# A change to a kernel

A Trainium2 kernel in raw Bass. Each change is traced through the code before it is run; then its result is given, and at the end why.

## The inputs

From the reference program:

~~~python
kernel_name = 'mk_decoder_preln_d4_seqx_r8_7e2dc1'
~~~

The reference program's inputs, by name, type and shape:

~~~text
x: float32 [4, 256, 128]
ctx_1024: float32 [4, 256, 128]
itok_BxS_0_511: int32 [4, 256]
L0_attn_W_Q: float32 [8, 128, 16]
L0_attn_W_K: float32 [8, 128, 16]
L0_attn_W_V: float32 [8, 128, 16]
L0_attn_W_G: float32 [128, 128]
L0_attn_W_O: float32 [128, 128]
L0_attn_gn_weight: float32 [128]
L0_attn_gn_bias: float32 [128]
L0_xattn_w_q: float32 [128, 128]
L0_xattn_w_kv: float32 [128, 16]
L0_xattn_w_concat: float32 [128, 128]
L0_ffn_router_w: float32 [16, 128]
L0_ffn_gate_up_proj: float32 [16, 128, 256]
L0_ffn_down_proj: float32 [16, 128, 128]
L0_ffn_shared_gate_w: float32 [512, 128]
L0_ffn_shared_up_w: float32 [512, 128]
L0_ffn_shared_down_w: float32 [128, 512]
L1_attn_q: float32 [128]
L1_attn_k: float32 [128]
L1_attn_log_decay: float32 [16]
L1_attn_norm_weight: float32 [128]
L1_attn_o_w: float32 [128, 128]
L1_xattn_w_kv_comp: float32 [128, 32]
L1_xattn_w_q_down: float32 [128, 48]
L1_xattn_w_q_up: float32 [48, 1024]
L1_xattn_w_q_rope: float32 [48, 1024]
L1_xattn_w_k_up: float32 [32, 1024]
L1_xattn_w_k_rope: float32 [32, 64]
L1_xattn_w_v_up: float32 [32, 1024]
L1_xattn_w_out: float32 [1024, 128]
L1_ffn_router_indices: int32 [256, 2]
L1_ffn_routing_weights: float32 [256, 8]
L1_ffn_gate_up_proj: float32 [8, 128, 256]
L1_ffn_gate_up_proj_bias: float32 [8, 256]
L1_ffn_down_proj: float32 [8, 128, 128]
L1_ffn_down_proj_bias: float32 [8, 128]
L2_attn_Wq: float32 [128, 128]
L2_attn_bq: float32 [128]
L2_attn_Wk: float32 [128, 128]
L2_attn_bk: float32 [128]
L2_attn_Wv: float32 [128, 128]
L2_attn_bv: float32 [128]
L2_attn_Wo: float32 [128, 128]
L2_attn_bo: float32 [128]
L2_xattn_Wq: float32 [128, 128]
L2_xattn_bq: float32 [128]
L2_xattn_Wk: float32 [128, 128]
L2_xattn_bk: float32 [128]
L2_xattn_Wv: float32 [128, 128]
L2_xattn_bv: float32 [128]
L2_xattn_Wo: float32 [128, 128]
L2_xattn_bo: float32 [128]
L2_ffn_ln1_w: float32 [128]
L2_ffn_ln1_b: float32 [128]
L2_ffn_w1: float32 [512, 128]
L2_ffn_b1: float32 [512]
L2_ffn_ln2_w: float32 [512]
L2_ffn_ln2_b: float32 [512]
L2_ffn_w2: float32 [128, 512]
L2_ffn_b2: float32 [128]
L3_attn_Wq: float32 [128, 1024]
L3_attn_bq: float32 [1024]
L3_attn_Wk: float32 [128, 1024]
L3_attn_bk: float32 [1024]
L3_attn_Wv: float32 [128, 1024]
L3_attn_bv: float32 [1024]
L3_attn_Wo: float32 [1024, 128]
L3_attn_bo: float32 [128]
L3_xattn_Wq: float32 [128, 128]
L3_xattn_bq: float32 [128]
L3_xattn_Wk: float32 [128, 128]
L3_xattn_bk: float32 [128]
L3_xattn_Wv: float32 [128, 128]
L3_xattn_bv: float32 [128]
L3_xattn_ln_g: float32 [128]
L3_xattn_ln_b: float32 [128]
L3_xattn_Wo: float32 [128, 128]
L3_xattn_bo: float32 [128]
L3_ffn_shared_up: float32 [512, 128]
L3_ffn_shared_gate: float32 [512, 128]
L3_ffn_shared_down: float32 [128, 512]
L3_ffn_routed_up: float32 [7, 512, 128]
L3_ffn_routed_gate: float32 [7, 512, 128]
L3_ffn_routed_down: float32 [7, 128, 512]
L3_ffn_router_w: float32 [7, 128]
~~~

## The kernel

This version passes the check below. Parts that the changes do not touch are left out, as marked.

~~~python
import math
from contextlib import ExitStack
import numpy as np
import concourse.bass as bass
from concourse import mybir
F32 = mybir.dt.float32
BF16 = mybir.dt.bfloat16
I32 = mybir.dt.int32
ALU = mybir.AluOpType
ACT = mybir.ActivationFunctionType
AX_X = mybir.AxisListType.X
B, L, D = 4, 256, 128
TOKENS = B * L
TILES = TOKENS // 128
HALVES = 2
MASKED = -1e30
WEIGHTS = {
    "l0_attn": dict(wq=(128, 256), wqs=(128, 256), wk=(128, 256), wks=(128, 256), wv=(128, 128), wg=(128, 128),
                    wo=(128, 128), gnw=(128, 1), gnb=(128, 1)),
# ... lines 20 to 25 left out
    "l1_ffn": dict(gate=(128, 8 * 128), up=(128, 8 * 128), gate_b=(128, 8), up_b=(128, 8), down=(128, 8 * 128),
                   down_b=(8, 128), route_w=(128, 2 * 8)),
    "l2_attn": dict(wq=(128, 128), wk=(128, 128), wv=(128, 128), wo=(128, 128), bq=(128, 1), bk=(128, 1),
                    bv=(1, 128), bo=(1, 128)),
    "l2_xattn": dict(wq=(128, 128), wk=(128, 128), wv=(128, 128), wo=(128, 128), bq=(128, 1), bk=(128, 1),
                     bv=(1, 128), bo=(1, 128)),
    "l2_ffn": dict(w1=(128, 512), b1=(128, 512), w2=(128, 512), b2=(128, 128), ln1w=(128, 128), ln1b=(128, 128),
                   ln2w=(128, 512), ln2b=(128, 512)),
    "l3_attn": dict(wq=(128, 1024), wk=(128, 1024), wv=(128, 1024), wo=(128, 1024), bq=(128, 8), bk=(128, 8),
                    bv=(128, 8), bo=(1, 128)),
    "l3_xattn": dict(wq=(128, 128), wk=(128, 128), wv=(128, 128), wo=(128, 128), bq=(1, 128), bk=(1, 128),
                     bv=(1, 128), bo=(1, 128), ln_g=(128, 1), ln_b=(128, 1)),
    "l3_ffn": dict(router=(128, 7), gate=(128, 8 * 512), up=(128, 8 * 512), down=(128, 8 * 512)),
}
BLOCKS = list(WEIGHTS)
def columns(block):
    return sum(c for _, c in WEIGHTS[block].values())
def pack(block, parts):
    out = np.zeros((128, columns(block)), np.float32)
    at = 0
    for name, (rows, cols) in WEIGHTS[block].items():
        out[:rows, at:at + cols] = np.ascontiguousarray(parts[name]).reshape(rows, cols)
        at += cols
    return out
def bf16_bits(a):
    bits = np.ascontiguousarray(a, np.float32).view(np.uint32).astype(np.uint64)
    return ((bits + 0x7FFF + ((bits >> 16) & 1)) >> 16).astype(np.uint16)
def split3(a):
    a = np.asarray(a, np.float32)
    parts = []
    for _ in range(3):
# ... lines 57 to 60 left out
CONST = dict(ident=128, tri3=384, cq=512, sq=512, ck=512, sk=512, iota16=16, iota8=8, key_index=6, rope_c=8 * 32, rope_s=8 * 32)
def constants():
# ... lines 63 to 73 left out
    t = {k: np.zeros((128, 2, L)) for k in ("cq", "sq", "ck", "sk")}
    for h in range(heads):
        for i in range(e):
# ... lines 77 to 79 left out
            t["cq"][r, g], t["sq"][r, g] = co * up, si * up
            t["ck"][r, g], t["sk"][r, g] = co * dn, si * dn
    for k, v in t.items():
        c[k] = v.reshape(128, -1)
# ... lines 84 to 87 left out
    cos, sin = np.cos(ang), np.sin(ang)
    tile = lambda a: np.tile(a.reshape(2, 128, -1).transpose(1, 0, 2), (1, 4, 1)).reshape(128, -1)
    c["rope_c"], c["rope_s"] = tile(cos), tile(sin)
    return np.concatenate([c[k].reshape(128, w) for k, w in CONST.items()], 1).astype(np.float32)
def alibi_slopes():
    start = 2 ** (-2 ** (-(math.log2(16) - 3)))
    return np.array([start * start ** i for i in range(16)], np.float32)
def stack_constants():
    pos = np.tile(np.arange(L, dtype=np.float32), B)
    s = alibi_slopes().reshape(8, 2)
    qb = split3(s[:, :, None] * pos)
    kb = split3(-s[:, :, None] * pos)
# ... lines 100 to 106 stand in the diff
    sel = np.zeros((128, 16, 128))
    for e in range(16):
        for p in range(3):
            sel[32 * p + e, e, :] = 1.0
    return bf16_bits(np.concatenate(parts + [sel.reshape(128, -1)], 1))
class Order:
    def __init__(self, engine, done):
        self.engine, self.done, self.n = engine, done, 0
    def __call__(self, instruction):
        self.n += 1
        instruction.then_inc(self.done, 1)
    def settle(self):
        self.engine.wait_ge(self.done, self.n)
class Space:
    def __init__(self, tile, size):
        self.tile, self.size, self.at, self.most = tile, size, 0, 0
    def reset(self):
        self.at = 0
    def __call__(self, cols, dtype=F32):
        words = cols if dtype != BF16 else (cols + 1) // 2
        a = self.tile[:, self.at:self.at + words]
        self.at += words
        self.most = max(self.most, self.at)
        assert self.at <= self.size, (self.at, self.size)
# ... lines 131 to 133 left out
def bcast(ap, at, n):
    a = ap.unsqueeze(at)
    shape = list(a.shape)
    shape[at] = n
    return a.broadcast_to(shape)
def layernorm(c, k):
    nc = c.nc
    var_ready, rstd_ready, xn_ready = c.sem("ln_var_ready"), c.sem("ln_rstd_ready"), c.sem("xn_ready")
    xt_psum, xt_ready = c.sem("xt_psum"), c.sem("xt_ready")
# ... lines 143 to 162 left out
    def scalar(act, own):
        for half in range(HALVES):
            act.wait_ge(xt_psum, TILES * k + 4 * half + 4)
            nc.scalar.copy(c.XT[:, 512 * half:512 * half + 512], c.PS[:, half, :]).then_inc(xt_ready, 1)
    return dict(vector=vector, gpsimd=gpsimd, tensor=tensor, scalar=scalar)
def add_output(c, name):
    out_psum = c.sem(name + "_out_psum")
    def vector(dve, own):
        for half in range(HALVES):
# ... lines 172 to 175 left out
def l0_attn(c, k):
    nc, W, PS = c.nc, c.W["l0_attn"], c.PS
    s = c.space
    QR = s(2048).rearrange("p (g t) -> p g t", g=2)
    KR = s(2048).rearrange("p (g t) -> p g t", g=2)
# ... lines 181 to 188 left out
    v_psum, v_ready, g_psum, g_ready = c.sem("l0_v_psum"), c.sem("l0_v_ready"), c.sem("l0_g_psum"), c.sem("l0_g_ready")
# ... lines 190 to 194 left out
    def tensor(pe, own):
        pe.wait_ge(c.loaded["l0_attn"], 16)
        pe.wait_ge(c.sem("xt_ready"), 2 * k + 2)
# ... lines 198 to 207 left out
            nc.tensor.matmul(PS[:, t // 4, (t % 4) * 128:(t % 4 + 1) * 128], c.XT[:, 128 * t:128 * t + 128], W["wv"],
                             start=True, stop=True).then_inc(v_psum, 1)
        for half in range(HALVES):
# ... lines 211 to 214 left out
        def scores(p):
# ... lines 216 to 218 left out
            for i in range(2):
# ... lines 220 to 222 left out
                q, kk = QR[r:r + 32, g, 256 * b:256 * b + 256], KR[r:r + 32, g, 256 * b:256 * b + 256]
# ... lines 224 to 226 left out
        def values(p):
            b, hp = p // 4, p % 4
            if p == 0:
                pe.wait_ge(v_ready, 2)
# ... lines 231 to 257 left out
    def vector(dve, own):
# ... lines 259 to 288 left out
        nc.vector.tensor_tensor(y3, y3, bcast(rstd, 2, 16), ALU.mult).then_inc(yn_ready, 1)
# ... lines 290 to 301 left out
        for half in range(HALVES):
# ... lines 303 to 306 left out
    def scalar(act, own):
        for half in range(HALVES):
            act.wait_ge(v_psum, 4 * half + 4)
            nc.scalar.copy(V[:, 4 * half:4 * half + 4, :], PS[:, half, :].rearrange("p (t d) -> p t d", d=D)).then_inc(v_ready, 1)
        for half in range(HALVES):
# ... lines 312 to 316 left out
        for half in range(HALVES):
# ... lines 318 to 320 left out
    return dict(tensor=tensor, vector=vector, gpsimd=gpsimd, scalar=scalar)
# ... lines 322 to 324 left out
def attention(c, n, *, max_scores, exp_scores, values, place_max, dv, heads_a_bank, normed, causal=False,
# ... lines 326 to 328 left out
    MX, MR, MP, MT, RD = work
# ... lines 330 to 332 left out
    RING = P.shape[1]
# ... lines 334 to 337 left out
        after = lambda v: lag + 8 * v + 11
        uses = sorted([(HEADS * (b + 1) + 2, "max", b) for b in range(B)] + [(after(v), "out", v) for v in range(UNITS // 8)])
        steps = after(UNITS // 8 - 1) + 1
    def tensor(pe, own):
# ... lines 342 to 370 left out
        def weighted_transposed(i):
# ... lines 372 to 375 left out
            p, row, col = P[:, i % RING, :], 32 * (h % 4), 256 * (h // 4 % 2)
# ... lines 377 to 391 left out
        def weighted(i):
# ... lines 393 to 399 left out
            for qc in range(2):
                at = (qc * heads_a_bank + h % heads_a_bank) * (dv + 1)
# ... lines 402 to 427 left out
    def scalar(act, own):
        for step in range(steps):
# ... lines 430 to 444 left out
            if 0 <= i < UNITS:
# ... lines 446 to 448 left out
                nc.scalar.activation(P[:, i % RING, 0:KEYS], PS[:, 3 + i % 2, 0:KEYS], ACT.Exp).then_inc(exp_done, 1)
    def vector(dve, own):
        def maxima(a):
            b, h = a // HEADS, head_order(a % HEADS)
            dve.wait_ge(qk1, a + 1)
            if causal:
# ... lines 455 to 459 left out
            if a % HEADS == HEADS - 1:
# ... lines 461 to 463 left out
                part = [MP[:, b % 2, :, 16 * i:16 * i + 16] for i in range(3)]
                own(nc.vector.tensor_scalar(part[0], m, -1.0, None, ALU.mult))
                own.settle()
                own(nc.vector.scalar_tensor_tensor(MR, m, -1.0, part[0], ALU.mult, ALU.subtract))
                own.settle()
                own(nc.vector.tensor_copy(part[1], MR))
                own.settle()
                nc.vector.tensor_tensor(part[2], MR, part[1], ALU.subtract).then_inc(max_parts, 1)
        def normalise(v):
            i = v * heads_a_bank
            dve.wait_ge(pv_done, i + heads_a_bank)
            o = PS[:, 5 + v % 2, 0:2 * heads_a_bank * (dv + 1)].rearrange("p (c h d) -> p c h d", c=2, d=dv + 1)
            own(nc.vector.reciprocal(RD[:, v % 2, :, :], o[:, :, :, dv]))
            own.settle()
            nc.vector.tensor_tensor(normed(i // HEADS, i % HEADS), o[:, :, :, 0:dv],
                                    bcast(RD[:, v % 2, :, :], 3, dv), ALU.mult).then_inc(norm_done, 1)
        def normalise_back(v):
# ... lines 481 to 484 left out
            nc.vector.tensor_tensor(normed(v // 2, 8 * (v % 2)), o[:, :, :, 0:dv],
                                    bcast(RD[:, v % 2, :, :], 3, dv), ALU.mult).then_inc(norm_done, 1)
        for step in range(steps + 3):
# ... lines 488 to 495 left out
                    normalise_back(i // 8)
            elif 0 <= i < UNITS and i % heads_a_bank == heads_a_bank - 1:
                normalise(i // heads_a_bank)
    def sync(sp, own):
        for b in range(B):
            sp.wait_ge(mt_ready, b + 1)
            place_max(sp, b, max_placed)
    return dict(tensor=tensor, scalar=scalar, vector=vector, sync=sync), NV
def attention_work(c, heads_a_bank, ring=4):
    s = c.space
    MX = s(2 * 32).rearrange("p (r c h) -> p r c h", r=2, c=2)
    MR = s(32).rearrange("p (c h) -> p c h", c=2)
# ... lines 508 to 514 stand in the diff
    own.settle()
    own(engine.tensor_tensor(rest, full, parts[:, 0, :], ALU.subtract))
    own.settle()
# ... lines 518 to 560 stand in the diff
            nc.tensor.matmul(bank[:, 128:256], q[:, 128:256], kk[:, 0:128], start=True, stop=True)
            nc.tensor.matmul(bank[:, 256:384], q[:, 128:256], kk[:, 128:256], start=True, stop=False)
            return nc.tensor.matmul(bank[:, 256:384], c.identb, c.mask_qk, start=False, stop=True)
# ... lines 564 to 570 stand in the diff
            nc.tensor.matmul(bank[:, 0:128], c.identb, c.mask_kq, start=False, stop=True)
            nc.tensor.matmul(bank[:, 256:384], kk[:, 128:256], q[:, 128:256], start=True, stop=False)
            return nc.tensor.matmul(bank[:, 256:384], c.identb, c.mask_kq, start=False, stop=True)
        nc.tensor.matmul(bank[:, 0:256], kk[:, 0:128], q, start=True, stop=True)
        return nc.tensor.matmul(bank[:, 256:512], kk[:, 128:256], q, start=True, stop=True)
    def values(b, kc, h):
# ... lines 577 to 595 stand in the diff
        for half in range(HALVES):
            if half == 0 and causal:
                pe.wait_ge(c.sem("xt_ready"), 2 * k + 2)
            nc.tensor.matmul(PS[0:KR, 4 + half, :], W["wk"], src[:, 512 * half:512 * half + 512], start=True, stop=True).then_inc(k_psum, 1)
        pe.wait_ge(c.sem("xt_ready"), 2 * k + 2)
        for half in range(HALVES):
            nc.tensor.matmul(PS[:, 2 + half, :], W["wq"], c.XT[:, 512 * half:512 * half + 512], start=True, stop=True).then_inc(q_psum, 1)
        VC = 8 if mqa else 128
        for t in range(TILES):
            out = PS[:, 6 + t // 4, (t % 4) * VC:(t % 4 + 1) * VC]
            last = nc.tensor.matmul(out, src[:, 128 * t:128 * t + 128], W["wv"], start=True, stop=mqa)
            if not mqa:
                last = nc.tensor.matmul(out, c.ones_row[0:1, :], W["bv"], start=False, stop=True)
# ... lines 609 to 616 left out
        for t in range(TILES):
            pe.wait_ge(ot_ready, t // 4 + 1)
            out = PS[:, 6 + t // 4, (t % 4) * 128:(t % 4 + 1) * 128]
            last = nc.tensor.matmul(out, OT[:, 128 * t:128 * t + 128], W["wo"], start=True, stop=mqa)
            if not mqa:
                last = nc.tensor.matmul(out, c.ones_row[0:1, :], W["bo"], start=False, stop=True)
            if t % 4 == 3:
                last.then_inc(out_psum, 1)
    def scalar(act, own):
        for half in range(HALVES):
            act.wait_ge(k_psum, half + 1)
            dst, ps = KF[0:KR, 512 * half:512 * half + 512], PS[0:KR, 4 + half, :]
            if mqa:
                nc.scalar.copy(dst, ps).then_inc(k_full, 1)
            else:
                nc.scalar.activation(dst, ps, ACT.Identity, bias=W["bk"]).then_inc(k_full, 1)
        for half in range(HALVES):
            act.wait_ge(v_psum, half + 1)
            if half == 0:
                act.wait_ge(v_ones, 2)
            VC = 8 if mqa else 128
            nc.scalar.copy(VA[:, 4 * half:4 * half + 4, :, 0:8],
                           PS[:, 6 + half, 0:4 * VC].rearrange("p (t h e) -> p t h e", t=4, e=8)).then_inc(v_ready, 1)
        main["scalar"](act, own)
        for half in range(HALVES):
            act.wait_ge(ot_psum, 4 * half + 4)
            nc.scalar.copy(OT[:, 512 * half:512 * half + 512], PS[:, half, :]).then_inc(ot_ready, 1)
    def vector(dve, own):
        for half in range(HALVES):
            dve.wait_ge(q_psum, half + 1)
            if mqa:
                own(nc.vector.tensor_scalar(QF[:, 512 * half:512 * half + 512], PS[:, 2 + half, :], SCALE, None, ALU.mult))
# ... lines 649 to 688 stand in the diff
    return stacked_attention(c, k, "l0_xattn", "mqa")
def l2_attn(c, k):
    return stacked_attention(c, k, "l2_attn", "causal")
def l2_xattn(c, k):
    return stacked_attention(c, k, "l2_xattn", "full")
def route_parts(c, n, own_engine, own, source, parts):
    nc = c.nc
    rest = c.route_rest[:, 0:parts.shape[1], 0:n]
    part = [parts[:, :, 32 * i:32 * i + n] for i in range(3)]
    own(nc.vector.tensor_copy(part[0], source))
    own.settle()
    own(nc.vector.tensor_tensor(rest, source, part[0], ALU.subtract))
    own.settle()
    own(nc.vector.tensor_copy(part[1], rest))
    own.settle()
    return nc.vector.tensor_tensor(part[2], rest, part[1], ALU.subtract)
def first_maximum(c, own, dst, value, maximum, scratch, iota):
    nc = c.nc
    n, e = value.shape[1], value.shape[2]
    order = bcast(iota, 1, n)
    own(nc.vector.tensor_tensor(scratch, value, bcast(maximum, 2, e), ALU.is_equal))
# ... lines 710 to 714 left out
    own(nc.vector.tensor_tensor(dst, scratch, bcast(c.route_max[:, 0:n], 2, e), ALU.is_equal))
    own.settle()
def gated_experts(c, k, name, experts, units, choose, scale_gate):
    nc, W, PS, s = c.nc, c.W[name], c.PS, c.space
    SX = s(2 * TOKENS).rearrange("p (r t) -> p r t", r=2)
    SG = s(2 * 512).rearrange("p (r t) -> p r t", r=2)
    H = s(2 * TOKENS).rearrange("p (r t) -> p r t", r=2)
    parts = s(TILES * 96, BF16).rearrange("p (t m) -> p t m", t=TILES)
    RT = s(TOKENS, BF16)[0:96, :]
    LG, A1, A2, A3, C = (s(TILES * experts).rearrange("p (t e) -> p t e", t=TILES) for _ in range(5))
    small = [s(TILES) for _ in range(4)]
# ... lines 726 to 730 left out
    order = [e for i, (e, *_) in enumerate(units) if e is not None and (i == 0 or units[i - 1][0] != e)]
    turn = {e: i for i, e in enumerate(order)}
# ... lines 733 to 737 left out
    def tensor(pe, own):
        pe.wait_ge(c.loaded[name], 16)
        pe.wait_ge(c.sem("xt_ready"), 2 * k + 2)
# ... lines 741 to 748 left out
        def spread_routes(e):
# ... lines 750 to 754 left out
            for half in range(HALVES):
                nc.tensor.matmul(PS[:, half, :], c.sel[0:96, e, :], RT[:, 512 * half:512 * half + 512], start=True, stop=True).then_inc(spread, 1)
        def gate_up(j):
            e, gate, up, _ = units[j]
            for half in range(HALVES):
# ... lines 760 to 830 left out
    def gpsimd(pool, own):
        pool.wait_ge(c.sem("ln_var_ready"), TILES * (k + 1))
        nc.gpsimd.memset(parts, 0.0).then_inc(parts_zero, 1)
    return dict(tensor=tensor, vector=vector, scalar=scalar, gpsimd=gpsimd)
# ... lines 835 to 852 left out
def l3_ffn(c, k):
# ... lines 854 to 860 left out
    def choose(dve, own, LG, A1, A2, A3, C, small, route_act):
# ... lines 862 to 864 left out
        nc.vector.tensor_tensor(A1, LG, bcast(top, 2, 7), ALU.subtract).then_inc(c.sem("l3_ffn_shifted"), 1)
# ... lines 866 to 891 left out
def l1_attn(c, k):
    nc, W, PS, s = c.nc, c.W["l1_attn"], c.PS, c.space
    qk, qks, lam, WO = s(1), s(1), s(1), s(128)
    V, O, SQ = s(TOKENS), s(TOKENS), s(TOKENS)
# ... lines 896 to 915 left out
    def scalar(act, own):
        act.wait_ge(c.loaded[n], 16)
        act.wait_ge(c.sem("xt_ready"), 2 * k + 1)
        nc.scalar.activation(lam, W["log_decay"], ACT.Sigmoid).then_inc(lam_ready, 1)
    def vector(dve, own):
        dve.wait_ge(c.loaded[n], 16)
        nc.vector.tensor_tensor(qk, W["q"], W["k"], ALU.mult).then_inc(qk_ready, 1)
        nc.vector.tensor_scalar(WO, W["wo"], W["norm"], None, ALU.mult).then_inc(wo_ready, 1)
# ... lines 924 to 927 left out
        for b in range(B):
            sl = slice(256 * b, 256 * b + 256)
            dve.wait_ge(c.sem("xt_ready"), 2 * k + 1 + b // 2)
# ... lines 931 to 941 left out
        for half in range(HALVES):
# ... lines 943 to 947 left out
    return dict(tensor=tensor, scalar=scalar, vector=vector, gpsimd=gpsimd)
def l1_ffn(c, k):
# ... lines 950 to 964 left out
    def sync(sp, own):
        sp.wait_ge(c.sem("xt_ready"), 2 * k + 1)
        sp.dma_start(idx.rearrange("p t j -> p (t j)"), c.ins["route"]).then_inc(idx_loaded, 16)
    def tensor(pe, own):
        pe.wait_ge(c.loaded[n], 16)
        pe.wait_ge(c.sem("xt_ready"), 2 * k + 2)
# ... lines 971 to 1048 left out
    def gpsimd(pool, own):
        pool.wait_ge(c.sem("ln_var_ready"), TILES * (k + 1))
# ... lines 1051 to 1056 left out
    return dict(sync=sync, tensor=tensor, scalar=scalar, vector=vector, gpsimd=gpsimd)
MAGIC = 12582912.0
def l2_ffn(c, k):
# ... lines 1060 to 1064 left out
    T = s(TILES * F).rearrange("p (t f) -> p t f", t=TILES)
    Q = s(TILES * F, BF16).rearrange("p (t f) -> p t f", t=TILES)
    QT = s(TILES * F, BF16).rearrange("p (t f) -> p t f", t=TILES)
# ... lines 1068 to 1109 left out
    def scalar(act, own):
        act.wait_ge(c.loaded[n], 16)
        act.wait_ge(c.sem("xt_ready"), 2 * k + 1)
# ... lines 1113 to 1174 left out
        for half in range(HALVES):
# ... lines 1176 to 1199 left out
    return dict(tensor=tensor, scalar=scalar, vector=vector, gpsimd=gpsimd)
def l3_xattn(c, k):
    nc, W, PS, s = c.nc, c.W["l3_xattn"], c.PS, c.space
    n = "l3_xattn"
    QX, KX, VX, O, OT = (s(TOKENS) for _ in range(5))
# ... lines 1205 to 1212 left out
    def tensor(pe, own):
        pe.wait_ge(c.loaded[n], 16)
        pe.wait_ge(c.sem("xt_ready"), 2 * k + 2)
# ... lines 1216 to 1228 left out
            nc.tensor.matmul(out, OT[:, 128 * t:128 * t + 128], W["wo"], start=True, stop=False)
            last = nc.tensor.matmul(out, c.ones_row[0:1, :], W["bo"], start=False, stop=True)
            if t % 4 == 3:
                last.then_inc(out_psum, 1)
    def scalar(act, own):
        for half in range(HALVES):
            for bank, dst, ready in ((2, QX, q_psum), (4, KX, k_psum), (6, VX, v_psum)):
                act.wait_ge(ready, half + 1)
                nc.scalar.copy(dst[:, 512 * half:512 * half + 512], PS[:, bank + half, :]).then_inc(copied, 1)
        for half in range(HALVES):
# ... lines 1239 to 1241 left out
        for half in range(HALVES):
# ... lines 1243 to 1245 left out
    def gpsimd(pool, own):
        for t in range(TILES):
# ... lines 1248 to 1251 left out
            nc.gpsimd.tensor_tensor(PR[:, t % 2, :].rearrange("p (h g d) -> p h g d", h=16, g=16), bcast(heads(QX, t), 2, 16),
                                    bcast(heads(KX, t), 1, 16), ALU.mult).then_inc(multiplied, 1)
        for t in range(TILES):
# ... lines 1255 to 1257 left out
            nc.gpsimd.tensor_tensor(PR[:, t % 2, :].rearrange("p (h d g) -> p h d g", h=16, d=8),
                                    bcast(E[:, t, :].rearrange("p (h g) -> p h g", h=16), 2, 8),
                                    bcast(heads(VX, t).rearrange("p g d -> p d g"), 1, 16), ALU.mult).then_inc(multiplied, 1)
# ... lines 1261 to 1264 left out
    def vector(dve, own):
        def softmax(half):
# ... lines 1267 to 1271 left out
            nc.vector.tensor_tensor(e, e, bcast(m, 2, 16), ALU.subtract).then_inc(shifted, 1)
# ... lines 1273 to 1277 left out
        for half in range(HALVES):
# ... lines 1279 to 1301 left out
    return dict(tensor=tensor, scalar=scalar, vector=vector, gpsimd=gpsimd)
def l1_xattn(c, k):
    nc, W, PS, s = c.nc, c.W["l1_xattn"], c.PS, c.space
    n = "l1_xattn"
    WINDOW, KD, R, HR = 3, 32, 64, 32
# ... lines 1307 to 1317 left out
    KG = s(TILES * WINDOW * 96).rearrange("p (t j e) -> p t j e", t=TILES, j=WINDOW)
# ... lines 1319 to 1328 left out
    sem = lambda x: c.sem(n + x)
# ... lines 1330 to 1335 left out
    def sync(sp, own):
        sp.wait_ge(c.sem("xt_ready"), 2 * k + 1)
        sp.dma_start(SEGI, c.ins["seg"].broadcast_to([128, TOKENS])).then_inc(seg_loaded, 16)
        sp.dma_start(segt_i, c.ins["seg_rows"]).then_inc(seg_loaded, 16)
    def tensor(pe, own):
        pe.wait_ge(c.loaded[n], 16)
        pe.wait_ge(c.sem("xt_ready"), 2 * k + 2)
        for half in range(HALVES):
            sl = slice(512 * half, 512 * half + 512)
            nc.tensor.matmul(PS[0:KD, 2 + half, :], W["kv_comp"], c.CTXT[:, sl], start=True, stop=True).then_inc(kv_psum, 1)
        for half in range(HALVES):
# ... lines 1347 to 1391 left out
        for half in range(HALVES):
# ... lines 1393 to 1407 left out
    def scalar(act, own):
        for half in range(HALVES):
            act.wait_ge(kv_psum, half + 1)
            nc.scalar.copy(KVT[:, 512 * half:512 * half + 512], PS[0:KD, 2 + half, :]).then_inc(kv_ready, 1)
        for half in range(HALVES):
# ... lines 1413 to 1419 left out
        for t in range(TILES):
            act.wait_ge(kg_psum, t + 1)
            nc.scalar.copy(KG[:, t, :, :], PS[:, 6 + t % 2, 0:288].rearrange("p (j e) -> p j e", j=WINDOW)).then_inc(kg_ready, 1)
# ... lines 1423 to 1428 left out
        for half in range(HALVES):
# ... lines 1430 to 1434 left out
    def vector(dve, own):
# ... lines 1436 to 1470 left out
        def rotate(t):
# ... lines 1472 to 1475 left out
            for dst, table in ((RC, "rope_c"), (RS, "rope_s")):
                tb = c.const[table][:, 32 * t:32 * t + 32]
                nc.vector.tensor_tensor(dst.rearrange("p (h e) -> p h e", e=32), ps, bcast(tb, 1, 32), ALU.mult).then_inc(q_read, 1)
# ... lines 1479 to 1500 left out
        nc.vector.tensor_tensor(SC, SC, bcast(mx, 2, WINDOW), ALU.subtract).then_inc(exp_ready, 1)
# ... lines 1502 to 1508 left out
        nc.vector.tensor_tensor(SC, SC, bcast(den, 2, WINDOW), ALU.mult).then_inc(probs_ready, 1)
# ... lines 1510 to 1521 left out
    def gpsimd(pool, own):
        for t in range(TILES):
# ... lines 1524 to 1533 left out
            for j in range(WINDOW):
# ... lines 1535 to 1537 left out
                nc.gpsimd.tensor_tensor(PR[:, i % 2, :, :], Q[:, t % 2, :, :], bcast(KG[:, t, j, :], 1, 16), ALU.mult).then_inc(prod, 1)
        pool.wait_ge(probs_ready, 1)
        for t in range(TILES):
            if t >= 2:
                pool.wait_ge(ov_ready, t - 1)
            nc.gpsimd.tensor_tensor(T1[:, t % 2, 0:512].rearrange("p (h e) -> p h e", e=KD), bcast(SC[:, t, 2, :], 2, KD),
                                    bcast(KG[:, t, 2, 64:96], 1, 16), ALU.mult).then_inc(part_ready, 1)
    return dict(sync=sync, tensor=tensor, scalar=scalar, vector=vector, gpsimd=gpsimd)
def l3_attn(c, k):
# ... lines 1547 to 1549 left out
    QT, KT = (s(3 * 2048).rearrange("p (r g t) -> p r g t", r=3, g=8) for _ in range(2))
    VB = s(2 * 2 * 16 * 65).rearrange("p (r c h e) -> p r c h e", r=2, c=2, h=16)
    ON = c.annex(2 * 2 * 1024).rearrange("p (r t m) -> p r t m", r=2, t=2)
    OT = c.annex(1024).rearrange("p (i t) -> p i t", i=8)
    MTR = s(2 * 8 * 256, BF16).rearrange("p (r g t) -> p r g t", r=2, g=8)
    bqs = s(8)
    work, P = attention_work(c, 2, ring=3)
# ... lines 1557 to 1573 left out
    def run_job(pe, j):
        step, kind, b, i = jobs[j]
# ... lines 1576 to 1582 left out
        if kind in "qk":
# ... lines 1584 to 1589 left out
            last = nc.tensor.matmul(bank, c.XT[:, 256 * b + 128 * kc:256 * b + 128 * kc + 128], W["wv"][:, 512 * half:512 * half + 512],
                                    start=True, stop=True)
# ... lines 1592 to 1599 left out
                nc.tensor.matmul(bank[:, 0:128], OT[:, ch, :], W["wo"][:, 128 * ch:128 * ch + 128], start=ch == 0, stop=False)
            last = nc.tensor.matmul(bank[:, 0:128], c.ones_row[0:1, :], bout, start=False, stop=True)
        last.then_inc(filled, 1)
    def leave(act, j):
        step, kind, b, i = jobs[j]
# ... lines 1605 to 1608 left out
        if kind in "qk":
# ... lines 1610 to 1620 left out
    def at(step):
        return [j for j in range(len(jobs)) if jobs[j][0] == step]
    def max_scores(b, h, bank):
        r, g = 64 * (h % 2), h // 2
        q, kk = QT[r:r + 64, b % 3, g, :], KT[r:r + 64, b % 3, g, :]
        nc.tensor.matmul(bank[:, 0:256], q[:, 0:128], kk, start=True, stop=True)
        return nc.tensor.matmul(bank[:, 256:512], q[:, 128:256], kk, start=True, stop=True)
    def exp_scores(b, h, bank):
        r, g = 64 * (h % 2), h // 2
        q, kk = QT[r:r + 64, b % 3, g, :], KT[r:r + 64, b % 3, g, :]
# ... lines 1631 to 1635 left out
    def place_max(sp, b, placed):
        for part in range(3):
            for r in range(2):
                sp.dma_start(MTR[64 * r + part:64 * r + part + 1, b % 2, :, :], work[3][16 * part + 8 * r:16 * part + 8 * r + 8, :]).then_inc(placed, 16)
    place_max.dmas = 6
    def start_batch(pe, b):
        if b > 0:
            pe.wait_ge(free, 1 + max(j for j in range(len(jobs)) if jobs[j][1] in "qk" and jobs[j][2] == b))
# ... lines 1644 to 1652 left out
    def extra_vector(dve, own, step):
        for j in at(step):
            if jobs[j][1] == "o":
                _, _, b, i = jobs[j]
# ... lines 1657 to 1661 left out
    main, _ = attention(c, n, max_scores=max_scores, exp_scores=exp_scores, values=values, place_max=place_max, dv=HD,
                        heads_a_bank=2, P=P, work=work, start_batch=start_batch, head_order=lambda h: (h % 2) * 8 + h // 2,
# ... lines 1664 to 1666 left out
    def tensor(pe, own):
        pe.wait_ge(c.loaded[n], 16)
        pe.wait_ge(c.sem("xt_ready"), 2 * k + 2)
        pe.wait_ge(fills, 2)
        for ch in range(8):
            last = nc.tensor.matmul(PS[0:1, 7, 0:128], W["bv"][:, ch:ch + 1], W["wo"][:, 128 * ch:128 * ch + 128], start=ch == 0, stop=ch == 7)
# ... lines 1673 to 1683 left out
    def vector(dve, own):
        dve.wait_ge(c.loaded[n], 16)
        nc.vector.tensor_scalar(bqs, W["bq"], HD ** -0.5, None, ALU.mult).then_inc(bias_ready, 1)
        dve.wait_ge(bout_psum, 1)
        nc.vector.tensor_tensor(bout, PS[0:1, 7, 0:128], W["bo"], ALU.add).then_inc(bout_ready, 1)
        main["vector"](dve, own)
        dve.wait_ge(free, len(jobs))
    def gpsimd(pool, own):
        pool.wait_ge(c.sem("ln_var_ready"), TILES * (k + 1))
# ... lines 1693 to 1697 left out
    return dict(tensor=tensor, scalar=scalar, vector=vector, gpsimd=gpsimd, sync=sync)
def reload(c, k, blocks, ins):
    def sync(sp, own):
        sp.wait_ge(c.sem("xt_ready"), 2 * k + 1)
        for block in blocks:
            sp.dma_start(c.weights[block], ins["w_" + block]).then_inc(c.loaded[block], 16)
    return dict(sync=sync)
# ... lines 1705 to 1731 left out
        for half in range(HALVES):
            act.wait_ge(ctx_psum, 4 * half + 4)
            nc.scalar.copy(c.CTXT[:, 512 * half:512 * half + 512], c.PS[:, 2 + half, :]).then_inc(ctx_ready, 1)
    return dict(sync=sync, gpsimd=gpsimd, vector=vector, tensor=tensor, scalar=scalar)
def build(nc, ins, out, stages):
    c = Core()
    with ExitStack() as ctx:
# ... lines 1739 to 1742 left out
        def sem(name):
            for group in (lasting, passing):
                if name in group:
                    return group[name]
            group = lasting if name in LASTING or name.endswith("_loaded") or name.endswith("_own") else passing
            group[name] = nc.alloc_semaphore(name=name)
            return group[name]
        stored, result_ready = sem("stored"), sem("result_ready")
        def sb(name, shape, dtype=F32):
            return ctx.enter_context(nc.sbuf_tensor(name, shape, dtype))[tuple(slice(None) for _ in shape)]
        c.sem = sem
# ... lines 1754 to 1761 left out
        c.const, at = {}, 0
# ... lines 1763 to 1775 left out
        for r, phases in enumerate(regions):
# ... lines 1777 to 1780 left out
            for i, phase in enumerate(phases):
                at_region = 0
                for b in phase:
# ... lines 1784 to 1789 left out
                    c.weights[b], c.W[b], at = tile, {}, 0
                    for name, (rows, cols) in WEIGHTS[b].items():
                        c.W[b][name] = tile[0:rows, at:at + cols]
                        at += cols
        size = SPACE
# ... lines 1795 to 1798 left out
        counts = dict.fromkeys(orders, 0)
        for first in range(0, len(stages), PHASE):
            phase = stages[first:first + PHASE]
            programs = [setup(c, ins)] if first == 0 else []
            for k, b in enumerate(phase, first):
# ... lines 1804 to 1818 left out
            with nc.Block() as block:
                @block.tensor
                def _(pe):
                    run(pe, "tensor")
                @block.scalar
                def _(act):
                    run(act, "scalar")
                @block.gpsimd
                def _(pool):
                    run(pool, "gpsimd")
                @block.vector
                def _(dve):
# ... lines 1831 to 1833 left out
                        nc.vector.tensor_copy(c.XN[:, 0:1, 0:1], c.XN[:, 0:1, 0:1]).then_inc(result_ready, 1)
                @block.sync
                def _(sp):
                    run(sp, "sync")
                    if last:
                        sp.wait_ge(result_ready, 1)
                        sp.dma_start(out.rearrange("(t p) d -> p t d", p=128), c.X).then_inc(stored, 16)
                        sp.wait_ge(stored, 16)
            if not last:
                nc.clear_and_free_semaphores(list(passing.values()))
                passing.clear()
                nc.all_engine_barrier()
# ... lines 1846 to 1856 stand in the diff
            o[:, :, :16] = w.transpose(1, 0, 2)
            return o.reshape(128, 256)
# ... lines 1859 to 1867 stand in the diff
                    s_down=a["shared_down_w"].T.reshape(4, 128, 128).transpose(1, 0, 2))
    if block == "l1_attn":
        return dict(q=col(a["q"]), k=col(a["k"]), log_decay=col(np.repeat(a["log_decay"], 8)), norm=col(a["norm_weight"]),
                    wo=a["o_w"].T, headsum=np.kron(np.eye(16), np.ones((8, 8))).astype(np.float32))
    if block == "l1_ffn":
        gu, gb = a["gate_up_proj"].transpose(1, 0, 2), a["gate_up_proj_bias"]
        return dict(gate=gu[:, :, ::2], up=gu[:, :, 1::2], gate_b=gb[:, ::2].T, up_b=gb[:, 1::2].T,
                    down=a["down_proj"].transpose(1, 0, 2), down_b=a["down_proj_bias"],
                    route_w=a["routing_weights"].reshape(2, 128, 8).transpose(1, 0, 2))
    if block == "l3_ffn":
        both = lambda n: np.concatenate([a["shared_" + n][None], a["routed_" + n]])
        return dict(router=a["router_w"].T, gate=both("gate").transpose(2, 0, 1), up=both("up").transpose(2, 0, 1),
                    down=both("down").reshape(8, 128, 4, 128).transpose(3, 0, 2, 1))
    if block == "l2_ffn":
        rep = lambda v: np.broadcast_to(v, (128, v.shape[0]))
        return dict(w1=a["w1"].T, b1=rep(a["b1"]), w2=a["w2"].T.reshape(4, 128, 128).transpose(1, 0, 2), b2=rep(a["b2"]),
                    ln1w=rep(a["ln1_w"]), ln1b=rep(a["ln1_b"]), ln2w=rep(a["ln2_w"]), ln2b=rep(a["ln2_b"]))
    if block == "l3_xattn":
        return dict(wq=a["Wq"].T, wk=a["Wk"].T, wv=a["Wv"].T, wo=a["Wo"].T, bq=a["bq"], bk=a["bk"], bv=a["bv"], bo=a["bo"],
                    ln_g=col(a["ln_g"]), ln_b=col(a["ln_b"]))
    if block == "l1_xattn":
        up = lambda w: w.reshape(-1, 16, 64).transpose(2, 1, 0)
        return dict(kv_comp=a["w_kv_comp"], q_down=a["w_q_down"], q_upT=up(a["w_q_up"]), q_rope=a["w_q_rope"],
                    k_upT=up(a["w_k_up"]), k_rope=a["w_k_rope"], v_upT=up(a["w_v_up"]), out=a["w_out"].reshape(16, 64, 128).transpose(1, 0, 2))
    if block == "l3_attn":
        return dict(wq=a["Wq"], wk=a["Wk"], wv=a["Wv"], wo=a["Wo"].reshape(8, 128, 128).transpose(1, 0, 2),
                    bq=a["bq"].reshape(8, 128).T, bk=a["bk"].reshape(8, 128).T, bv=a["bv"].reshape(8, 128).T, bo=a["bo"])
    raise KeyError(block)
def arrays_of(inputs, stages):
    low = {n[0].lower() + n[1:] if n.startswith("L") else n: v for n, v in inputs.items()}
    arrays = {"x": np.ascontiguousarray(np.asarray(inputs["x"]).reshape(TOKENS, D)),
              "ctx": np.ascontiguousarray(np.asarray(inputs["ctx_1024"]).reshape(TOKENS, D)),
              "seg": np.ascontiguousarray(np.asarray(inputs["itok_BxS_0_511"]).reshape(1, TOKENS)),
              "seg_rows": np.ascontiguousarray(np.asarray(inputs["itok_BxS_0_511"]).reshape(TILES, 128).T),
              "route": np.ascontiguousarray(np.asarray(inputs["L1_ffn_router_indices"]).reshape(2, 128, 2).transpose(1, 0, 2).reshape(128, 4)),
# ... lines 1903 to 1907 left out
def program(nc, arrays, stages):
    ins = {n: nc.dram_tensor("in_" + n, a.shape, mybir.dt.from_np(a.dtype), kind="ExternalInput").ap() for n, a in arrays.items()}
    out = nc.dram_tensor("out_x", [TOKENS, D], F32, kind="ExternalOutput").ap()
    build(nc, ins, out, stages)
def kernel(**inputs):
# ... lines 1913 to 1918 left out
    return r.results[0]["out_x"].reshape(B, L, D)
~~~

## The check

Each version is built for the chip and then run in the instruction-level simulator with its race detector on. The run must end, and the outputs must be finite and agree with the reference within bounds. A version can fail by a data race, a semaphore race, a deadlock, NaN or inf, wrong values, a read of memory that it has not written, or a refusal by the build. The simulator fills memory that was never written with NaN and refuses most reads of bytes that still belong to an earlier tile.

## Change 1, to the kernel above

~~~diff
--- before.py
+++ after.py
@@ -100,7 +100,8 @@
     one = bf16_bits(np.ones((2, 3, 8, TOKENS)))
     q = np.concatenate([one, qb.transpose(2, 0, 1, 3)], 1)
     k = np.concatenate([kb.transpose(2, 0, 1, 3), one, one], 1)
-    return np.ascontiguousarray(q), np.ascontiguousarray(k)
+    halves = lambda a: np.ascontiguousarray(a.reshape(2, -1, 8, HALVES, 512).transpose(0, 1, 3, 2, 4))
+    return halves(q), halves(k)
 def small_constants():
     m, n = np.arange(128)[:, None], np.arange(128)[None, :]
     parts = [np.eye(128), np.where(n <= m, 0.0, MASKED), np.where(m <= n, 0.0, MASKED), ((m % 64) < 3) * np.ones((128, 128))]
@@ -508,7 +509,7 @@
     MP = s(2 * 96, BF16).rearrange("p (r c m) -> p r c m", r=2, c=2)
     MT = s(256, BF16)[0:48, :]
     RD = s(2 * 2 * heads_a_bank).rearrange("p (r c h) -> p r c h", r=2, c=2)
-    P = s(ring * 512).rearrange("p (r k) -> p r k", r=ring)
+    P = s(ring * 512).rearrange("p (r k) -> p r k", r=ring) if ring else None
     return (MX, MR, MP, MT, RD), P
 def split_parts(engine, own, parts, rest, full):
     own(engine.tensor_copy(parts[:, 0, :], full))
@@ -518,43 +519,45 @@
     own(engine.tensor_copy(parts[:, 1, :], rest))
     own.settle()
     return engine.tensor_tensor(parts[:, 2, :], rest, parts[:, 1, :], ALU.subtract)
-Q_SLOTS = (0, 0, 1, 1, 0, 2)
-K_SLOTS = (0, 1, 0, 1, 2, 0)
+Q_RUNS = ((0, 3, 0), (3, 2, 1), (5, 1, 2))
+K_RUNS = ((0, 3, 0), (3, 2, 0), (5, 1, 0))
 def stacked_attention(c, k, name, kind):
     nc, W, PS, s = c.nc, c.W[name], c.PS, c.space
     mqa, causal = kind == "mqa", kind == "causal"
     SCALE = 8 ** -0.5
     MROW = 54 if causal else 48
-    QS = s(8 * TOKENS, BF16).rearrange("p (g t) -> p g t", g=8)
+    QS = s(8 * TOKENS, BF16).rearrange("p (f g t) -> p f g t", f=2, g=8)
     KG = 1 if mqa else 8
-    KS = s(KG * TOKENS, BF16).rearrange("p (g t) -> p g t", g=KG)
+    KS = s(2 * KG * TOKENS, BF16).rearrange("p (f r g t) -> p f r g t", f=2, r=2, g=KG)
     QF, KF = s(TOKENS), s(TOKENS)
-    QP, KP = (s(3 * TOKENS, BF16).rearrange("p (i t) -> p i t", i=3) for _ in range(2))
+    shared = s(3 * TOKENS)
+    QP, KP = (shared[:, 1536 * i:1536 * i + 1536].bitcast(BF16).rearrange("p (i t) -> p i t", i=3) for i in range(2))
+    P = shared[:, 0:2048].rearrange("p (r k) -> p r k", r=4)
+    OU = shared[:, 2048:3072].rearrange("p (r t) -> p r t", r=2)
     rest_q, rest_k = s(TOKENS), s(TOKENS)
     ON = rest_k.rearrange("p (t d) -> p t d", t=TILES)
     VH = 1 if mqa else 16
     VAF = s(TILES * VH * 9 + 24)
     VA = VAF[:, 0:TILES * VH * 9].rearrange("p (t h e) -> p t h e", t=TILES, h=VH)
-    OT, OU = s(TOKENS), s(TOKENS).rearrange("p (r t) -> p r t", r=2)
-    work, P = attention_work(c, 8)
+    OT = rest_q
+    work, _ = attention_work(c, 8, ring=0)
     KR = 8 if mqa else 128
-    scratch_q = c.nc.dram_tensor(name + "_scratch_q", [3, 128, TOKENS], BF16, kind="Internal").ap()
-    scratch_k = c.nc.dram_tensor(name + "_scratch_k", [3, KR, TOKENS], BF16, kind="Internal").ap()
+    scratch_q = c.nc.dram_tensor(name + "_scratch_q", [2, 3, 128, 512], BF16, kind="Internal").ap()
+    scratch_k = c.nc.dram_tensor(name + "_scratch_k", [2, 3, KR, 512], BF16, kind="Internal").ap()
     q_psum, k_psum, v_psum = (c.sem(name + x) for x in ("_q_psum", "_k_psum", "_v_psum"))
     q_full, k_full, v_ready, v_ones = (c.sem(name + x) for x in ("_q_full", "_k_full", "_v_ready", "_v_ones"))
     q_parts, k_parts = c.sem(name + "_q_parts"), c.sem(name + "_k_parts")
     q_saved, k_saved, q_stacked, k_stacked = (c.sem(name + x) for x in ("_q_saved", "_k_saved", "_q_stacked", "_k_stacked"))
     ot_psum, ot_ready, out_psum = c.sem(name + "_ot_psum"), c.sem(name + "_ot_ready"), c.sem(name + "_out_psum")
     src = c.XT if causal else c.CTXT
-    Q_DMAS = 12 + (1 if causal else 0) * 2
-    K_DMAS = 12 + (6 if mqa else 2)
-    def rows(b, h, n, qc=None):
-        r = 64 * (h % 2)
-        q = QS[r:r + n, h // 2, 256 * b:256 * b + 256]
-        kk = KS[r:r + n, 0 if mqa else h // 2, 256 * b:256 * b + 256]
-        return q, kk
+    ALL_Q = 2 if causal else 0
+    A_HALF = 2 * len(Q_RUNS)
+    zeroed, k_constant = c.sem(name + "_zeroed"), c.sem(name + "_k_constant")
+    def rows(b, h):
+        f, at = b // 2, 256 * (b % 2)
+        return QS[:, f, h // 2, at:at + 256], KS[:, f, h % 2, 0 if mqa else h // 2, at:at + 256]
     def max_scores(b, h, bank):
-        q, kk = rows(b, h, MROW)
+        q, kk = rows(b, h)
         if causal:
             nc.tensor.matmul(bank[:, 0:128], q[:, 0:128], kk[:, 0:128], start=True, stop=False)
             nc.tensor.matmul(bank[:, 0:128], c.identb, c.mask_qk, start=False, stop=True)
@@ -564,7 +567,7 @@
         nc.tensor.matmul(bank[:, 0:256], q[:, 0:128], kk, start=True, stop=True)
         return nc.tensor.matmul(bank[:, 256:512], q[:, 128:256], kk, start=True, stop=True)
     def exp_scores(b, h, bank):
-        q, kk = rows(b, h, MROW + 3)
+        q, kk = rows(b, h)
         if causal:
             nc.tensor.matmul(bank[:, 128:256], kk[:, 0:128], q[:, 128:256], start=True, stop=True)
             nc.tensor.matmul(bank[:, 0:128], kk[:, 0:128], q[:, 0:128], start=True, stop=False)
@@ -577,19 +580,25 @@
         at = 9 * ((2 * b + kc) * VH + (0 if mqa else h))
         return VAF[:, at:at + 32]
     def place_max(sp, b, placed):
+        if b == 0:
+            sp.wait_ge(k_saved, 16 * HALVES)
         for part in range(3):
             for r in range(2):
-                sp.dma_start(QS[64 * r + MROW + part:64 * r + MROW + part + 1, :, 256 * b:256 * b + 256],
+                row, at = 64 * r + MROW + part, 256 * (b % 2)
+                sp.dma_start(QS[row:row + 1, b // 2, :, at:at + 256],
                              work[3][16 * part + 8 * r:16 * part + 8 * r + 8, :]).then_inc(placed, 16)
     place_max.dmas = 6
-    def start(pe):
-        pe.wait_ge(q_stacked, 16 * Q_DMAS)
-        pe.wait_ge(k_stacked, 16 * K_DMAS)
-        pe.wait_ge(v_ready, 2)
-        pe.wait_ge(v_ones, 2)
+    def start_batch(pe, b):
+        if b % 2 == 0:
+            pe.wait_ge(q_stacked, 16 * (ALL_Q + A_HALF * (b // 2 + 1)))
+            pe.wait_ge(k_stacked, 16 * A_HALF * (b // 2 + 1))
+            pe.wait_ge(k_constant, 16 * 2)
+        if b == 0:
+            pe.wait_ge(v_ready, 2)
+            pe.wait_ge(v_ones, 2)
     main, NV = attention(c, name, max_scores=max_scores, exp_scores=exp_scores,
                          values=values, place_max=place_max, dv=8, transposed=OU,
-                         heads_a_bank=8, causal=causal, start=start, P=P, work=work, head_order=lambda h: (h % 2) * 8 + h // 2,
+                         heads_a_bank=8, causal=causal, start_batch=start_batch, P=P, work=work, head_order=lambda h: (h % 2) * 8 + h // 2,
                          normed=lambda b, h: ON[:, 2 * b:2 * b + 2, 8 * h:8 * h + 64].rearrange("p c (h d) -> p c h d", d=8))
     def tensor(pe, own):
         pe.wait_ge(c.loaded[name], 16)
@@ -649,40 +658,48 @@
             else:
                 own(nc.vector.tensor_scalar(QF[:, 512 * half:512 * half + 512], PS[:, 2 + half, :], W["bq"], SCALE, ALU.add, ALU.mult))
         own.settle()
-        split_parts(nc.vector, own, QP, rest_q, QF).then_inc(q_parts, 1)
+        for half in range(HALVES):
+            cols = slice(512 * half, 512 * half + 512)
+            split_parts(nc.vector, own, QP[:, :, cols], rest_q[:, cols], QF[:, cols]).then_inc(q_parts, 1)
         main["vector"](dve, own)
         c.add(name)(dve, own)
     def gpsimd(pool, own):
-        pool.wait_ge(k_full, 2)
-        split_parts(nc.gpsimd, own, KP[0:KR], rest_k[0:KR], KF[0:KR]).then_inc(k_parts, 1)
+        pool.wait_ge(c.sem("ln_var_ready"), TILES * (k + 1))
+        nc.gpsimd.memset(QS, 0.0).then_inc(zeroed, 1)
+        nc.gpsimd.memset(KS, 0.0).then_inc(zeroed, 1)
+        for half in range(HALVES):
+            cols = slice(512 * half, 512 * half + 512)
+            pool.wait_ge(k_full, half + 1)
+            split_parts(nc.gpsimd, own, KP[0:KR, :, cols], rest_k[0:KR, cols], KF[0:KR, cols]).then_inc(k_parts, 1)
+            pool.wait_ge(k_parts, half + 1)
+            pool.dma_start(scratch_k[half].rearrange("i p t -> p i t"), KP[0:KR, :, cols]).then_inc(k_saved, 16)
+            pool.wait_ge(k_saved, 16 * (half + 1))
+            for r in range(2):
+                for slot, n, part in K_RUNS:
+                    src_rows = scratch_k[half, part:part + n, 0 if mqa else 64 * r:8 if mqa else 64 * r + 64, :]
+                    src_rows = src_rows.rearrange("i (e g) t -> i e (g t)", e=8)
+                    dst = KS[64 * r + 8 * slot:64 * r + 8 * (slot + n), half, r].rearrange("p g t -> p (g t)")
+                    pool.dma_start(dst, src_rows).then_inc(k_stacked, 16)
         nc.gpsimd.memset(VAF[:, TILES * VH * 9:], 0.0).then_inc(v_ones, 1)
         nc.gpsimd.memset(VA[:, :, :, 8:9], 1.0).then_inc(v_ones, 1)
     def sync(sp, own):
         sk, sq = c.ins["stack_k"].bitcast(BF16), c.ins["stack_q"].bitcast(BF16)
-        sp.wait_ge(c.sem("xt_ready"), 2 * k + 1)
+        sp.wait_ge(zeroed, 2)
         for r in range(2):
             if causal:
-                sp.dma_start(KS[64 * r + 48:64 * r + 57, :, :], sk[r]).then_inc(k_stacked, 16)
-                sp.dma_start(QS[64 * r + 48:64 * r + 54, :, :], sq[r]).then_inc(q_stacked, 16)
-            elif mqa:
-                for i in range(3):
-                    sp.dma_start(KS[64 * r + 48 + i:64 * r + 49 + i, 0, :], sk[r, 3 + i, 0:1, :]).then_inc(k_stacked, 16)
+                sp.dma_start(KS[64 * r + 48:64 * r + 57, :, r], sk[r]).then_inc(k_constant, 16)
+                sp.dma_start(QS[64 * r + 48:64 * r + 54], sq[r]).then_inc(q_stacked, 16)
             else:
-                sp.dma_start(KS[64 * r + 48:64 * r + 51, :, :], sk[r, 3:6]).then_inc(k_stacked, 16)
-        sp.wait_ge(k_parts, 1)
-        sp.dma_start(scratch_k.rearrange("i p t -> p i t"), KP[0:KR]).then_inc(k_saved, 16)
-        sp.wait_ge(q_parts, 1)
-        sp.dma_start(scratch_q.rearrange("i p t -> p i t"), QP).then_inc(q_saved, 16)
-        sp.wait_ge(k_saved, 16)
-        kd = scratch_k.rearrange("i (g r e) t -> i r e g t", r=1 if mqa else 2, e=8)
-        for r in range(2):
-            for slot, part in enumerate(K_SLOTS):
-                sp.dma_start(KS[64 * r + 8 * slot:64 * r + 8 * slot + 8, :, :], kd[part, 0 if mqa else r]).then_inc(k_stacked, 16)
-        sp.wait_ge(q_saved, 16)
-        qd = scratch_q.rearrange("i (g r e) t -> i r e g t", r=2, e=8)
-        for r in range(2):
-            for slot, part in enumerate(Q_SLOTS):
-                sp.dma_start(QS[64 * r + 8 * slot:64 * r + 8 * slot + 8, :, :], qd[part, r]).then_inc(q_stacked, 16)
+                sp.dma_start(KS[64 * r + 48:64 * r + 51, :, r], sk[r, 3:6, :, 0:KG]).then_inc(k_constant, 16)
+        for half in range(HALVES):
+            sp.wait_ge(q_parts, half + 1)
+            sp.dma_start(scratch_q[half].rearrange("i p t -> p i t"), QP[:, :, 512 * half:512 * half + 512]).then_inc(q_saved, 16)
+            sp.wait_ge(q_saved, 16 * (half + 1))
+            for r in range(2):
+                for slot, n, part in Q_RUNS:
+                    src_rows = bcast(scratch_q[half, part, 64 * r:64 * r + 64, :].rearrange("(e g) t -> e (g t)", e=8), 0, n)
+                    dst = QS[64 * r + 8 * slot:64 * r + 8 * (slot + n), half].rearrange("p g t -> p (g t)")
+                    sp.dma_start(dst, src_rows).then_inc(q_stacked, 16)
         main["sync"](sp, own)
     return dict(tensor=tensor, vector=vector, gpsimd=gpsimd, scalar=scalar, sync=sync)
 def l0_xattn(c, k):
@@ -1846,11 +1863,12 @@
 BUILDERS = dict(l0_attn=l0_attn, l0_xattn=l0_xattn, l0_ffn=l0_ffn, l1_attn=l1_attn, l1_xattn=l1_xattn, l1_ffn=l1_ffn,
                 l2_attn=l2_attn, l2_xattn=l2_xattn, l2_ffn=l2_ffn, l3_attn=l3_attn, l3_xattn=l3_xattn, l3_ffn=l3_ffn)
 PHASE = 4
-SPACE = 21600
+SPACE = 22200
 def weights_of(inp, block):
     a = {n[len(block) + 1:]: np.asarray(v) for n, v in inp.items() if n.startswith(block + "_")}
     swap = lambda w: w.reshape(*w.shape[:-1], -1, 2)[..., ::-1].reshape(w.shape)
     col = lambda v: v.reshape(-1, 1)
+    by_place = lambda w: np.moveaxis(w.reshape(-1, 8, 2, 8), 1, 3).reshape(w.shape)
     if block == "l0_attn":
         def pad(w):
             o = np.zeros((128, 8, 32), np.float32)
@@ -1859,9 +1877,10 @@
         return dict(wq=pad(a["W_Q"]), wqs=pad(swap(a["W_Q"])), wk=pad(a["W_K"]), wks=pad(swap(a["W_K"])),
                     wv=a["W_V"].transpose(1, 0, 2), wg=a["W_G"], wo=a["W_O"], gnw=col(a["gn_weight"]), gnb=col(a["gn_bias"]))
     if block == "l0_xattn":
-        return dict(wq=a["w_q"], wk=a["w_kv"][:, :8], wv=a["w_kv"][:, 8:], wo=a["w_concat"])
+        return dict(wq=by_place(a["w_q"]), wk=a["w_kv"][:, :8], wv=a["w_kv"][:, 8:], wo=a["w_concat"])
     if block in ("l2_attn", "l2_xattn"):
-        return dict(wq=a["Wq"], wk=a["Wk"], wv=a["Wv"], wo=a["Wo"], bq=a["bq"], bk=a["bk"], bv=a["bv"], bo=a["bo"])
+        return dict(wq=by_place(a["Wq"]), wk=by_place(a["Wk"]), wv=a["Wv"], wo=a["Wo"], bq=by_place(a["bq"]),
+                    bk=by_place(a["bk"]), bv=a["bv"], bo=a["bo"])
     if block == "l0_ffn":
         return dict(router=a["router_w"].T, gate_up=a["gate_up_proj"].transpose(1, 0, 2), down=a["down_proj"].transpose(1, 0, 2),
                     s_gate=a["shared_gate_w"].T, s_up=a["shared_up_w"].T,
~~~

### Trace

1. The diff, hunk by hunk.
   - `stack_constants`: each array becomes `(2, rows, 2, 8, 512)`.
   - `attention_work`: `ring=0` gives no P.
   - `stacked_attention` setup: QS is `(f g t)`, KS is `(f r g t)`. QP, KP, P and OU share one 3072-word buffer, and OT is `rest_q`. The scratch tensors gain a half index. New semaphores are `_zeroed` and `_k_constant`.
   - `rows`, `max_scores` and `exp_scores` use all 128 partitions.
   - `place_max` gains a `k_saved` wait, and `start` becomes `start_batch`.
   - Vector and gpsimd split per half. K's stacking DMAs move to the Pool queue, Q's stay on sync.
   - `SPACE` becomes 22200, and `by_place` permutes the weight columns.

2. Constant shapes. `q` has 3+3 rows, so `sq[r]` is (6, 2, 8, 512) and `QS[64r+48:64r+54]` is (6, 2, 8, 512). `sk[r]` is (9, 2, 8, 512), as is `KS[64r+48:64r+57, :, r]`. For mqa, KG is 1 and `sk[r, 3:6, :, 0:KG]` is (3, 2, 1, 512), which matches KS. Rows 3:6 of `k` are `one`, as needed against the three max rows. These agree.

3. Weight order. `w.reshape(-1, 8, 2, 8)` has axes (row, g, r, e). `moveaxis(1, 3)` gives (row, r, e, g), so the column is 64r+8e+g. The scratch slice `64 * r:64 * r + 64` read as `(e g) t -> e (g t)` gives row e, then g, then t. The destination has partitions 64r+8·slot+e and free order (g t). The biases `bq` and `bk` take the same permutation. `wv` and `wo` keep head order, and V is not stacked. Values agree.
   Runs: Q slots 0-2 take part 0, slots 3-4 part 1, slot 5 part 2, equal to (0,0,0,1,1,2). K slots take (0,1,2,0,1,0). The pairs are 00, 01, 02, 10, 11, 20. The old set (00, 01, 10, 11, 02, 20) is the same.

4. Does a 128-row contraction mix two heads? `KS[:, f, r]` receives data only on rows 64r..64r+56; the other half stays zero from `nc.gpsimd.memset(KS, 0.0)`. Q's other-head rows therefore meet zero. In `max_scores` the max rows of QS are still zero, because `place_max(b)` follows that batch's maxima. Rows 57-63 are zeroed in both operands, so no unwritten byte is read.

5. Space, in words for the full kind. Old: QS 4096 + KS 4096 + QF/KF 2048 + QP/KP 3072 + rests 2048 + VAF 1176 + OT/OU 2048 + work 352 + P 2048 = 20984. New: 4096 + 8192 + 2048 + 3072 + 2048 + 1176 + 352 = 20984. That fits 22200 by 1216 words (4864 bytes). The global growth is 600 words, 2400 bytes per partition; the remaining SBUF allocations are in left-out lines, so that total cannot be formed.

6. Can P overwrite QP or KP while they are in use? P covers words 0:2048, QP 0:1536, KP 1536:3072, so P slot 0 covers QP part 0 in both halves. The first exp must have batch 0's maxima placed. `place_max` runs on sync after both `sp.wait_ge(q_saved, 16 * (half + 1))`, and for b=0 after `sp.wait_ge(k_saved, 16 * HALVES)`. Both scratch saves have finished reading by then. The exact wait on `placed` is in left-out lines of `attention`. `OU` and `OT` are filled later still. The aliasing closes on the `k_saved` wait.

7. Zeroing order. Sync's DMAs wait `zeroed` at 2. Pool's own DMAs into KS have no such wait. They follow `own.settle()` and `pool.wait_ge(k_parts, half + 1)`, completions of later Pool instructions. The Trainium skill says each Q7 core does its shares in turn and an instruction completes only when all eight are done, so a later completion covers the memset. The memset's start waits `ln_var_ready` at `TILES * (k + 1)`, as in `gated_experts`. This closes.

8. DRAM round trip. `pool.wait_ge(k_parts, ...)` precedes the save, and `pool.wait_ge(k_saved, 16 * (half + 1))` precedes the reads. The half-1 save is issued only after `k_saved` reached 16, so 32 means both. The Q side is alike. No suspicion remains on `k_saved` or `q_saved`.

9. The partial waits on the stacking semaphores. `A_HALF` is 2·3 = 6. Batch 0 on the PE waits `k_stacked` ≥ 16·6·1 = 96, and `q_stacked` ≥ 96 (128 when causal). Batch 2 waits 192 and 192 (224).
   Writers of `k_stacked`: half 0 issues 6 Pool DMAs of +16 each, half 1 issues 6 more on the same semaphore. What lies between the groups? `pool.wait_ge(k_full, 2)`, the split, `k_parts` at 2, and `k_saved` at 32. None is a wait on `k_stacked`. Unless something else orders them, half 1's DMAs may thus be in flight while one of half 0's has not landed.
   Example, if nothing else orders them: five of half 0's DMAs are complete (80) and one half-1 DMA is complete (16). The total would then be 96, batch 0 would proceed, and one KS slot of half 0 would still be zero.

10. Does the queue order rescue it? All 12 use the Pool queue. The Trainium skill's DMA page says that DMAs through one engine or queue are not ordered in completion and that two DMAs in flight sharing a semaphore can fill each other's count. Could the wait on half 1's save serve? It is a semaphore of another DMA, and completion of a later DMA says nothing of an earlier one's other engines. No wait on `k_stacked` itself closes it.
    On sync the picture repeats: half 0's six Q DMAs, then `q_parts` 2, `q_saved` 32, then six more on `q_stacked`, with no wait on `q_stacked`. In the causal kind the two constant DMAs join the same count. The old code waited only for the totals `16 * Q_DMAS` and `16 * K_DMAS`, which no mix could meet early.

11. Is half 1 perhaps held back until the PE has passed batch 0's wait? Half 1's K needs `k_full` 2, from a matmul issued before the main attention; `q_parts` comes from vector before `main["vector"]`. Neither depends on batch 0's scores. The wait and half 1's increments are unordered.

12. Deadlock check. Pool needs `k_full` from scalar, scalar needs `k_psum`; the `v_ones` memsets come after the K work, which otherwise waits only for Pool's own instructions and DMAs. Sync needs `zeroed` from Pool's first lines. `place_max` b=0 needs `k_saved` from Pool, which does not wait on sync. No cycle. `k_constant` counts two DMAs and is waited at 32, its total.

13. Operand shapes of the new DMAs. Destination (24, 4096) against source (3, 8, 4096) has equal counts, and partitions stay in dim 0 on the SBUF side. The source broadcast of step 0 is permitted for a source. `place_max` already pairs a (1, 8, 256) destination with an 8-row source. A builder refusal is not shown by the printed lines.

14. Weighing. Layout, values, aliasing and space close. The fault that stands is that of steps 9 and 10: the batch-0 wait on `q_stacked` can be met by half 1's increments, in every stacked block and on every run as an unordered pair, though the bytes may still happen to land in time. The forecast is a semaphore race; the main doubt is whether the detector takes same-queue DMAs as completing in order, in which case the version would pass.

Verdict before the run: it fails with a semaphore race (chance of passing: 44 in 100).

### Result

The version failed with a semaphore race.

~~~text
SemaphoreRace: PE (I-373) waits for semaphore $160 l0_xattn_q_stacked >= 96, which can be met by SP (I-2720) (incremented it to 16), SP (I-2721) (incremented it to 32), SP (I-2722) (incremented it to 48), SP (I-2723) (incremented it to 64), SP (I-2724) (incremented it to 80), SP (I-2725) (incremented it to 96) and also by SP (I-2721) (incremented it to 32), SP (I-2722) (incremented it to 48), SP (I-2723) (incremented it to 64), SP (I-2724) (incremented it to 80), SP (I-2725) (incremented it to 96), SP (I-2729) (incremented it to 112): on hardware the wait may pass after either.
~~~

## Trying a fix

Step 10 found it: PE (I-373) needs l0_xattn_q_stacked >= 96, half 0's six Q DMAs, I-2720 to I-2725. Half 1's I-2729 can replace I-2720. Step 9 suspects the same slip in K. Each issuing queue must wait for half 0's full count before stacking half 1.

~~~diff
--- before.py
+++ after.py
@@ -675,4 +675,6 @@
             pool.dma_start(scratch_k[half].rearrange("i p t -> p i t"), KP[0:KR, :, cols]).then_inc(k_saved, 16)
             pool.wait_ge(k_saved, 16 * (half + 1))
+            if half == 1:
+                pool.wait_ge(k_stacked, 16 * A_HALF)
             for r in range(2):
                 for slot, n, part in K_RUNS:
@@ -696,4 +698,6 @@
             sp.dma_start(scratch_q[half].rearrange("i p t -> p i t"), QP[:, :, 512 * half:512 * half + 512]).then_inc(q_saved, 16)
             sp.wait_ge(q_saved, 16 * (half + 1))
+            if half == 1:
+                sp.wait_ge(q_stacked, 16 * (ALL_Q + A_HALF))
             for r in range(2):
                 for slot, n, part in Q_RUNS:
~~~

Half 1's increments now follow every increment that the batch 0 waits count: 96 for K, and 96 or, when causal, 128 for Q. Each new wait needs only DMAs already issued by its own engine, so no cycle arises. No semaphore or space is added. The remaining risk is a fault hidden by the first one, such as the ordering of Pool's memset of KS before its DMAs, or the shared buffer. That risk is moderate. Chance of passing: 79 in 100.

The patched version passed the check.

The run confirms that waiting for half 0's full count on both issuing engines clears the check; the patched version was not run on a chip. The patch cures the fault. "Each issuing queue must wait" is too strong: separate semaphores for each half, on Q and K alike, would also do. The `k_stacked` hunk was not tested alone.

## Why change 1 failed

The rule, from the Trainium skill's DMA page, is that a wait can be filled by a later DMA sharing the semaphore, because one queue does not order completions. That page reports stale reads on trn2 from such sharing; by the message, PE's wait can be met without I-2720's increment. The former kernel waited for `16 * Q_DMAS` and `16 * K_DMAS`, the whole totals, which no mix could meet early.

The trace in hindsight. The forecast was right. Steps 9 to 11 decided it, and their conclusion holds for `q_stacked`, as do the counts 96, 128, 192 and 224 and the 20984 words of step 5. Step 10's "says nothing" is too broad: the page says it of a later one-engine DMA, and also says that an engine's semaphore increment lands only after all its earlier writes, so a save spread over all 16 engines could order the halves on a chip; by the message, the checker did not count that as order for the increments of SP's Q DMAs here. Step 9's "one KS slot" fits only the one-slot run; the others cover three or two slots. Step 6 rested partly on the unseen wait on `placed`, and step 4 on the unseen source of `mt_ready`; the patched version's pass shows no fault in either. Step 14's doubt is settled for this case: by the message, the checker did not take the increments of SP's Q DMAs here as landing in order.

To carry over. When a wait for all of a semaphore's DMA increments is split into waits for partial totals, check that each later group's DMAs cannot be issued before the earlier group's total is reached; otherwise make the issuing engine wait for that total, or give each group its own semaphore.
